# A change to a kernel

A Trainium2 kernel in Tile for eight cores. Each change is traced through the code before it is run; then its result is given, and at the end why.

## The inputs

From the reference program:

~~~python
kernel_name = 'mk_xattn_ffn_d1_seqx_r4_675066'
~~~

The reference program's inputs, by name, type and shape, before any split over the cores:

~~~text
x: bfloat16 [8, 256, 512]
ctx_2048: bfloat16 [8, 256, 512]
L0_xattn_Wq: bfloat16 [512, 512]
L0_xattn_bq: bfloat16 [512]
L0_xattn_Wkv: bfloat16 [512, 1024]
L0_xattn_bkv: bfloat16 [1024]
L0_xattn_Wp: bfloat16 [512, 512]
L0_xattn_bp: bfloat16 [512]
L0_ffn_w_gating: bfloat16 [2, 512, 2048]
L0_ffn_w_linear: bfloat16 [2048, 512]
~~~

## The kernel

This version passes the check below. Lines that stand in the diff are not repeated here, as marked.

~~~python
import math
import concourse.bass as bass
import concourse.masks as masks
from concourse import mybir
DT = mybir.dt
AF = mybir.ActivationFunctionType
ALU = mybir.AluOpType
AX = mybir.AxisListType
BF, F32, F16, I16, U16, U8 = DT.bfloat16, DT.float32, DT.float16, DT.int16, DT.uint16, DT.uint8
ET = mybir.EngineType
LN255 = math.log(255.0)
RND16 = float(2.0**30)
BIG = 3.0e38
BANK = 2048
H3 = "p (h d) -> p h d"
def input_shard_spec():
    c8 = ("core_a", "core_b", "hbm")
    return {
        "x": (c8, None, None),
        "ctx_2048": (c8, None, None),
        "L0_ffn_w_gating": (None, None, c8),
        "L0_ffn_w_linear": (c8, None),
    }
def kernel(tc, ins, outs):
    nc = tc.nc
    out = outs[0]
    x, ctx = ins["x"], ins["ctx_2048"]
    Wq, bq = ins["L0_xattn_Wq"], ins["L0_xattn_bq"]
    Wkv, bkv = ins["L0_xattn_Wkv"], ins["L0_xattn_bkv"]
    Wp, bp = ins["L0_xattn_Wp"], ins["L0_xattn_bp"]
    Wg, Wl = ins["L0_ffn_w_gating"], ins["L0_ffn_w_linear"]
    scale = 1.0 / math.sqrt(32.0)
    with (
        tc.sbuf_pool(name="const", bufs=1) as cp,
        tc.sbuf_pool(name="work", bufs=2) as wp,
        tc.sbuf_pool(name="pp", bufs=3) as p3,
        tc.psum_pool(name="ps", bufs=1) as ps,
    ):
        count = [0]
        def bank(b, n=1, dt=F32):
            count[0] += 1
            return ps.tile([128, n * BANK // (2 if dt == BF else 4)], dt, name=f"bk{count[0]}", offset=b * BANK)
        def w4(w):
            return w[:].rearrange("p (a c) -> p a c", a=4)
        ctx_sb = cp.tile([128, 2, 512], BF, name="ctx_sb", tag="x10")
        x_sb = cp.tile([128, 2, 512], BF, name="x_sb")
        wk_sb = cp.tile([128, 2048], BF, name="wk_sb", tag="wk")
        wv_sb = cp.tile([128, 2048], BF, name="wv_sb", tag="wv")
        wq_sb = cp.tile([128, 2048], BF, name="wq_sb", tag="wq")
        wp_sb = cp.tile([128, 4, 512], BF, name="wp_sb")
        bkv_sb = cp.tile([128, 1024], BF, name="bkv_sb")
        bq_sb = cp.tile([128, 512], BF, name="bq_sb")
        bp_sb = cp.tile([128, 512], BF, name="bp_sb")
        for b_sb in (bkv_sb, bq_sb, bp_sb):
            nc.vector.memset(b_sb[:], 0.0)
        wgr = cp.tile([128, 2048], BF, name="wgr", tag="wgr")
        wlr = cp.tile([128, 2, 512], BF, name="wlr")
        nc.sync.dma_start(out=ctx_sb[:], in_=ctx[0].rearrange("(t p) c -> p t c", p=128))
# ... lines 59 to 68 stand in the diff
        nc.sync.dma_start(out=bp_sb[0:1, :], in_=bp[None, :])
        kt = [cp.tile([128, 8, 256], BF, name=f"kt{g}") for g in range(4)]
        vall = cp.tile([128, 8, 2, 512], BF, name="vall")
        vmx_all = cp.tile([128, 8, 4], F32, name="vmx_all")
        wg_all = cp.tile([128, 8, 2048], BF, name="wg_all")
        wl_all = cp.tile([128, 8, 1024], BF, name="wl_all")
        y0_all = nc.dram_tensor("y0_all", [8, 128, 512], BF)
        y1_all = cp.tile([128, 8, 512], BF, name="y1_all")
        wga = wg_all[:].rearrange("p r (u a f) -> p r u a f", u=2, a=4)
        wla = wl_all[:].rearrange("p r (b c) -> p r b c", b=2)
        idb = cp.tile([128, 128], BF, name="idb")
        ones = cp.tile([128, 256], BF, name="ones")
        mhalf = cp.tile([128, 1], F32, name="mhalf")
        l255 = cp.tile([128, 1], F32, name="l255")
        qz = [cp.tile([128, 4, 256], BF, name=f"qz{j}") for j in range(4)]
        dens = [cp.tile([128, 16, 4], F32, name=f"den{t}") for t in range(2)]
        with tc.collective(
            replica_groups=[list(range(8))],
            shared_outs=[t[:] for t in (*kt, vall, vmx_all, wg_all, wl_all, y1_all)] + [y0_all[:, :, :]],
            sems=10,
        ) as cc:
            arrivals = []
            def send(dst, src, k, pat="R p f -> S p R f"):
                inc = cc.remote_dma_broadcast_einops(dst, src, remote_sem=cc.sems[k], repeat=pat)
                return lambda: arrivals.append(cc.wait_inc(cc.sems[k], inc, acquire=[dst]))
            def ln_stats(src):
                st = wp.tile([128, 6], F32, name="st")
                nc.vector.bn_stats(out=st[:], in_=src)
# ... lines 97 to 103 stand in the diff
            def e4m3_bits(d):
                du = d.bitcast(U16)
                nc.vector.tensor_scalar(out=du, in0=du, scalar1=RND16, scalar2=-RND16, op0=ALU.add, op1=ALU.add)
            def e4m3_up(d):
                nc.vector.tensor_scalar(out=d, in0=d.bitcast(F16), scalar1=2.0**8, scalar2=None, op0=ALU.mult)
            def proj(dst, aT, w_sb, b_ap):
                for a in range(4):
                    nc.tensor.matmul(dst, lhsT=aT[:, a, :], rhs=w_sb[:, a, :], start=(a == 0), stop=False)
                nc.tensor.matmul(dst, lhsT=ones[:, 0:128], rhs=b_ap, start=False, stop=True)
            def transpose4(dst, src):
                for a in range(4):
                    nc.tensor.transpose(dst[:, a], src[:, a * 128:(a + 1) * 128], idb[:])
            with tc.manual_schedule(engines={ET.PE, ET.DVE, ET.Activation, ET.Pool}):
                dm = cp.tile([128, 512], BF, name="dm")
                nc.vector.memset(dm[:], 0.0)
                nc.vector.memset(ones[:], 0.0)
                nc.vector.memset(ones[0:1, :], 1.0)
                nc.vector.memset(mhalf[:], -0.5)
                nc.vector.memset(l255[:], LN255)
                masks.make_identity(nc, idb[:])
                for t in range(2):
                    nc.gpsimd.memset(dens[t][:], 0.0)
                for j in range(4):
                    nc.vector.memset(qz[j][:].rearrange("p a c -> p (a c)").bitcast(DT.uint32), 0)
                scratch = bank(7)
                def spin(n):
                    for _ in range(n):
                        nc.tensor.matmul(scratch[:], lhsT=dm[:, 0:128], rhs=dm[:], start=True, stop=True)
                spin(7)
                ctxT = cp.tile([128, 4, 256], BF, name="ctxT", tag="ctxT")
                pc = bank(1, 1, BF)[:].rearrange("p (a t q) -> p a t q", a=4, t=2)
                for t in range(2):
                    transpose4(pc[:, :, t], ctx_sb[:, t])
# ... lines 137 to 142 stand in the diff
                pk0 = bank(2)[:, 0:256].rearrange("p (t c) -> p t c", t=2)
                for t in range(2):
                    proj_cols(pk0[:, t], cv[:, :, t], wk_sb, bkv_sb, 0, 128)
# ... lines 146 to 152 stand in the diff
                    st = wp.tile([128, 6], F32, name="st")
                    nc.vector.bn_stats(out=st[:], in_=x_sb[:, t, :])
                    nc.vector.bn_aggr(out=mv[:, t], in_=st[:])
                ve = cp.tile([128, 2], F32, name="xve")
                nc.vector.tensor_scalar(out=ve[:], in0=mv[:, :, 1], scalar1=1e-5, scalar2=None, op0=ALU.add)
                xrs = cp.tile([128, 2], F32, name="xrs")
                nc.gpsimd.tensor_tensor(out=xrs[:], in0=ve[:], in1=mhalf[:].to_broadcast([128, 2]), op=ALU.pow)
                xT = cp.tile([128, 4, 256], BF, name="xT")
                xv = xT[:].rearrange("p a (t q) -> p a t q", t=2)
                px = [bank(5, 1, BF)[:, 0:512].rearrange("p (a q) -> p a q", a=4), bank(6, 1, BF)[:, 0:512].rearrange("p (a q) -> p a q", a=4)]
                def x_norm(t):
                    nc.vector.tensor_scalar(out=xn[:, t, :], in0=x_sb[:, t, :], scalar1=mv[:, t, 0:1], scalar2=xrs[:, t:t + 1], op0=ALU.subtract, op1=ALU.mult)
                    transpose4(px[t], xn[:, t])
                    nc.scalar.copy(xv[:, :, t], px[t])
                def quant(name, src, n, floor, f=None):
                    mx = wp.tile([128, n], F32, name=name + "mx")
                    nc.vector.tensor_reduce(out=mx[:], in_=src, axis=AX.X, op=ALU.max, apply_absolute_value=True)
                    sc = wp.tile([128, n], F32, name=name + "sc")
                    nc.vector.tensor_scalar(out=sc[:], in0=mx[:], scalar1=1.0 / 127.0, scalar2=floor, op0=ALU.mult, op1=ALU.max)
                    rc = wp.tile([128, n], F32, name=name + "rc")
                    nc.vector.reciprocal(rc[:], sc[:])
                    if f is not None:
                        s2 = wp.tile([128, n], F32, name=name + "s2")
                        nc.vector.tensor_scalar(out=s2[:], in0=sc[:], scalar1=f, scalar2=None, op0=ALU.mult)
                        sc = s2
                    return sc, rc
                def bc(a, n):
                    return a.unsqueeze(2).to_broadcast([128, n, 32])
                kd0 = cp.tile([128, 2, 128], BF, name="kd0")
                ki0 = cp.tile([128, 2, 128], I16, name="ki0")
                k0v = "p t (h d) -> p (t h) d"
                pk0h = pk0.rearrange(k0v, d=32)
                ksc, krc = quant("k0", pk0h, 8, 1e-8)
                x_norm(0)
                nc.vector.tensor_tensor(out=ki0[:].rearrange(k0v, d=32), in0=pk0h, in1=bc(krc[:], 8), op=ALU.mult)
                nc.vector.tensor_tensor(out=kd0[:].rearrange(k0v, d=32), in0=ki0[:].rearrange(k0v, d=32), in1=bc(ksc[:], 8), op=ALU.mult)
                ktl = cp.tile([128, 4, 256], BF, name="ktl", tag="ktl")
                pkt0 = bank(1, 1, BF)[:, 0:256].rearrange("p (t q) -> p t q", t=2)
                for t in range(2):
                    nc.tensor.transpose(pkt0[:, t], kd0[:, t], idb[:])
# ... lines 193 to 213 stand in the diff
                def v_proj(i):
                    for g in (2 * i, 2 * i + 1):
                        for a in range(4):
                            nc.tensor.matmul(pv[i][:, g % 2], lhsT=w4(wv_sb)[:, a, g * 128:(g + 1) * 128], rhs=ctxT[:, a, :], start=(a == 0), stop=False)
                        nc.tensor.matmul(pv[i][:, g % 2], lhsT=bkv_sb[:, 512 + g * 128:512 + (g + 1) * 128], rhs=ones[:, 0:256], start=False, stop=True)
                    nc.scalar.copy(vsb[:, 2 * i:2 * i + 2], pv[i])
                pqt0 = bank(7, 1, BF)[:, 0:128]
                nc.tensor.transpose(pqt0, qd0, idb[:])
# ... lines 222 to 239 stand in the diff
                        for g in range(3):
                            nc.tensor.transpose(pkt[:, g, t], kd[:, t, g * 128:(g + 1) * 128], idb[:])
# ... lines 242 to 249 stand in the diff
                def q0_rest():
                    T[0]["qd"] = q_quant("q0r", T[0]["q"], 12)
                def q0_turn():
# ... lines 253 to 283 stand in the diff
                    t, h = divmod(u, 16)
                    g, j = divmod(h, 4)
                    pm = p3.tile([128, 4], F32, name="pm")
                    tiles = []
# ... lines 288 to 294 stand in the diff
                                             rhs=kt[g][:, 2 * (c0 + c):2 * (c0 + c) + 2, :].rearrange("p r k -> p (r k)"), start=True, stop=True)
                        nc.vector.tensor_reduce(out=pm[:, i:i + 1], in_=s[:], axis=AX.X, op=ALU.min)
                        for e in slots.get((u, i), ()):
                            e()
                    state[u] = pm, tiles
                def finish_unit(u):
                    t, h = divmod(u, 16)
                    pm, tiles = state.pop(u)
                    n = len(tiles)
                    bias = p3.tile([128, 1], F32, name="bias")
                    junk = p3.tile([128, 4], F32, name="junk")
# ... lines 306 to 312 stand in the diff
                            in_=s[:].rearrange("p (r b w) -> p r b w", b=2, w=128),
                            func=AF.Exp, scale=-1.0, bias=bias[:], accum_out=dens[t][:, h, i:i + 1])
                    return pu
                def turn_p(pu):
                    pT = p3.tile([128, 8, 128], U16, name="pT", bufs=4)
                    tr = nc.sync.dma_start(out=pT[:], in_=pu[:].rearrange("p r w b -> p (r w b)").bitcast(U16), transpose=True)
                    if not first_tr:
                        first_tr.append(tr)
                        for w in arrivals:
                            tc.add_manual_dep(tr.ins, w.ins.name, mybir.DependencyInfo(mybir.DependencyClass.Sync, mybir.DependencyReason.DATA), reason="remote writes end before crossbar transposes")
                    return pT
                def cast(pT, parts=None):
                    pb = p3.tile([128, 8, 128, 2], BF, name="pb", bufs=3)
                    for eng, a, b in parts or [(nc.gpsimd.tensor_copy, 0, 8)]:
                        eng(pb[:, a:b].rearrange("p r q b -> p (r q b)"), pT[:, a:b].rearrange("p r q -> p (r q)").bitcast(U8))
                    return pb
                def pvs(u, pb):
                    t, h = divmod(u, 16)
                    if t not in o_tiles:
                        o_tiles[t] = bank(0)
                    for k in range(16):
# ... lines 334 to 344 stand in the diff
                    T[t]["on"] = on
                def turn_pe(t, src, b):
                    T[t]["pt"] = bank(b, 1, BF)[:, 0:512].rearrange("p (a q) -> p a q", a=4)
                    transpose4(T[t]["pt"], T[t][src])
                def turn_copy(t, dst):
                    T[t][dst] = wp.tile([128, 4, 128], BF, name="turn")
                    nc.vector.tensor_copy(T[t][dst][:], T[t]["pt"])
                def project(t, b):
                    T[t]["ap"] = bank(b)
                    proj(T[t]["ap"][:], T[t]["oT"], wp_sb, bp_sb[:])
                def residual(t):
                    x1 = cp.tile([128, 2, 512], BF, name=f"x1_{t}", tag=f"x1{t}")[:].rearrange("p a b -> p (a b)").bitcast(F32)
                    nc.vector.tensor_tensor(out=x1, in0=T[t]["ap"][:], in1=x_sb[:, t, :], op=ALU.add)
                    T[t]["x1"] = x1
# ... lines 359 to 374 stand in the diff
                                             rhs=T[t]["x2T"][:, a], start=(a == 0), stop=(a == 3))
                    return gp
                gsb = cp.tile([128, 2048], BF, name="gsb", tag="wk")
# ... lines 378 to 385 stand in the diff
                    for f in fs:
                        nc.tensor.matmul(yp[:], lhsT=acts[t][:, f], rhs=wla[:, f // 2, f % 2, :], start=(f == 0), stop=(f == 15))
                    return yp
                def emit_y(t, yp):
                    y = wp.tile([128, 512], BF, name="y")
                    nc.vector.tensor_tensor(out=y[:], in0=yp[:], in1=T[t]["x1"], op=ALU.add)
                    T[t]["y"] = y
                def send_y(t):
                    if t == 0:
                        send(y0_all[:, :, :], T[t]["y"][:], 8, "R p f -> S R p f")()
                        nc.sync.dma_start(out=out[:, 0:128, :], in_=y0_all[:, :, :])
                    else:
                        w1 = send(y1_all[:], T[t]["y"][:], 9)
                        tc.add_manual_dep(cc.last_trigger.ins, arrivals[-1].ins.name, mybir.DependencyInfo(mybir.DependencyClass.Sync, mybir.DependencyReason.DATA), reason="transposes of all cores end before writes into their SBUF")
                        w1()
                        nc.sync.dma_start(out=out[:, 128:256, :].rearrange("r p c -> p r c"), in_=y1_all[:])
                def v_scale():
                    vm = cp.tile([128, 4], F32, name="vm")
                    nc.vector.tensor_reduce(out=vm[:], in_=vmx_all[:].rearrange("p r g -> p g r"), axis=AX.X, op=ALU.max)
                    vs = cp.tile([128, 4], F32, name="vs")
                    nc.vector.tensor_scalar(out=vs[:], in0=vm[:], scalar1=1.0 / 127.0, scalar2=1e-8, op0=ALU.mult, op1=ALU.max)
                    vr = cp.tile([128, 4], F32, name="vr")
                    nc.vector.reciprocal(vr[:], vs[:])
# ... lines 409 to 416 stand in the diff
                    for t in range(2):
                        for g in range(4):
                            nc.tensor.transpose(pvt[:, t, g * 128:(g + 1) * 128], T[0]["vd"][:, g, t * 128:(t + 1) * 128], idb[:])
                    vl = cp.tile([128, 2, 512], BF, name="vl", tag="ktl")
                    nc.scalar.copy(vl[:], pvt)
                    wait_v = send(vall[:].rearrange("p r t c -> p r (t c)"), vl[:].rearrange("p t c -> p (t c)"), 7)
                    late[0]()
                    late[2]()
                    wait_v()
                def q1_proj():
# ... lines 427 to 468 stand in the diff
                for u in range(32):
                    pus[u] = finish_unit(u)
                    for e in head[u]:
                        e()
                    if u + 1 < 32:
                        fill(u + 1)
                    for v in range(32):
                        if tr_at[v] == u:
                            pTs[v] = turn_p(pus.pop(v))
# ... lines 478 to 490 stand in the diff
                nc.scalar.activation(out=gsb[:], in_=gsb[:], func=AF.Gelu_apprx_tanh)
# ... lines 492 to 526 stand in the diff
                emit_y(1, yp1)
                send_y(1)
~~~

## The check

Each version is built for the chip and then run in the instruction-level simulator with its race detector on. The run must end, and the outputs must be finite and agree with the reference within bounds. A version can fail by a data race, a semaphore race, a deadlock, NaN or inf, wrong values, a read of memory that it has not written, or a refusal by the build. The simulator fills memory that was never written with NaN and refuses most reads of bytes that still belong to an earlier tile. Tile gives a tile its slot at its first write; tiles of one tag take their slots in the order in which the code first writes them, while other ready work may be reordered; a deadlock over slots is found when the kernel is built.

## Change 1, to the kernel above

~~~diff
--- before.py
+++ after.py
@@ -59,10 +59,10 @@
         nc.scalar.dma_start(out=w4(wk_sb), in_=Wkv[:, 0:512].rearrange("(a p) c -> p a c", p=128))
         nc.sync.dma_start(out=x_sb[:], in_=x[0].rearrange("(t p) c -> p t c", p=128))
         nc.scalar.dma_start(out=bkv_sb[0:1, :], in_=bkv[None, :])
+        for u in range(2):
+            nc.sync.dma_start(out=wgr[:, u * 1024:(u + 1) * 1024].rearrange("p (a f) -> p a f", a=4), in_=Wg[u].rearrange("(a p) f -> p a f", p=128))
         nc.sync.dma_start(out=w4(wq_sb), in_=Wq[:, :].rearrange("(a p) c -> p a c", p=128))
         nc.scalar.dma_start(out=bq_sb[0:1, :], in_=bq[None, :])
-        for u in range(2):
-            nc.sync.dma_start(out=wgr[:, u * 1024:(u + 1) * 1024].rearrange("p (a f) -> p a f", a=4), in_=Wg[u].rearrange("(a p) f -> p a f", p=128))
         nc.sync.dma_start(out=w4(wv_sb), in_=Wkv[:, 512:1024].rearrange("(a p) c -> p a c", p=128))
         nc.sync.dma_start(out=wlr[:], in_=Wl[:, :].rearrange("(b p) c -> p b c", p=128))
         nc.sync.dma_start(out=wp_sb[:], in_=Wp[:, :].rearrange("(a p) c -> p a c", p=128))
@@ -97,7 +97,7 @@
                 mv = wp.tile([128, 2], F32, name="mv")
                 nc.vector.bn_aggr(out=mv[:], in_=st[:])
                 ve = wp.tile([128, 1], F32, name="ve")
-                nc.vector.tensor_scalar(out=ve[:], in0=mv[:, 1:2], scalar1=1e-5, scalar2=None, op0=ALU.add)
+                nc.vector.tensor_scalar(out=ve[:], in0=mv[:, 1:2], scalar1=1e-5, scalar2=2.0**16, op0=ALU.add, op1=ALU.mult)
                 rs = wp.tile([128, 1], F32, name="rs")
                 nc.gpsimd.tensor_tensor(out=rs[:], in0=ve[:], in1=mhalf[:], op=ALU.pow)
                 return mv, rs
@@ -137,6 +137,8 @@
                 cv = ctxT[:].rearrange("p a (t q) -> p a t q", t=2)
                 nc.vector.tensor_copy(cv[:, :, 0], pc[:, :, 0])
                 nc.scalar.copy(cv[:, :, 1], pc[:, :, 1])
+                wgf, wlf = wgr[:], wlr[:].rearrange("p b c -> p (b c)")
+                nc.scalar.mul(wgf.bitcast(F16), wgf, 2.0**-8)
                 spin(3)
                 def proj_cols(dst, aT, w_sb, b_sb, c0, c1):
                     proj(dst, aT, w4(w_sb)[:, :, c0:c1], b_sb[:, c0:c1])
@@ -146,7 +148,6 @@
                 pkr = [bank(3 + t)[:, 0:384] for t in range(2)]
                 for t in range(2):
                     proj_cols(pkr[t], cv[:, :, t], wk_sb, bkv_sb, 128, 512)
-                wgf, wlf = wgr[:], wlr[:].rearrange("p b c -> p (b c)")
                 xn = cp.tile([128, 2, 512], BF, name="xn", tag="x11")
                 mv = cp.tile([128, 2, 2], F32, name="xmv")
                 for t in range(2):
@@ -193,21 +194,20 @@
                 nc.scalar.copy(ktl[:, 0].rearrange("p (t q) -> p t q", t=2), pkt0)
                 waits = [send(kt[0][:], ktl[:, 0], 0)]
                 waits[0]()
-                def q_quant(name, pq, n):
+                def q_quant(name, pq, n, eng=None):
                     sc, rc = quant(name, pq.rearrange(H3, d=32), n, 1e-8 / scale, -scale)
                     qi = cp.tile([128, 512], I16, name=name + "i", tag="qi")[:, 0:n * 32]
                     nc.vector.tensor_tensor(out=qi.rearrange(H3, d=32), in0=pq.rearrange(H3, d=32), in1=bc(rc[:], n), op=ALU.mult)
                     qd = cp.tile([128, 512], BF, name=name + "d", tag="qd")[:, 0:n * 32]
-                    nc.vector.tensor_tensor(out=qd.rearrange(H3, d=32), in0=qi.rearrange(H3, d=32), in1=bc(sc[:], n), op=ALU.mult)
+                    (eng or nc.vector).tensor_tensor(out=qd.rearrange(H3, d=32), in0=qi.rearrange(H3, d=32), in1=bc(sc[:], n), op=ALU.mult)
                     return qd
-                nc.scalar.mul(wlf.bitcast(F16), wlf, 2.0**-8)
                 x_norm(1)
+                e4m3_bits(wgf)
+                nc.scalar.mul(wgf, wgf.bitcast(F16), 2.0**8)
+                late = [send(wg_all[:], wgf, 5)]
                 pq0 = bank(7)[:, 0:128]
                 proj_cols(pq0, xv[:, :, 0], wq_sb, bq_sb, 0, 128)
                 qd0 = q_quant("q0", pq0, 4)
-                e4m3_bits(wlf)
-                nc.scalar.mul(wlf, wlf.bitcast(F16), 2.0**8)
-                late = [send(wl_all[:], wlf, 6)]
                 pv = [bank(b)[:].rearrange("p (g k) -> p g k", g=2) for b in (5, 0)]
                 vsb = cp.tile([128, 4, 256], F32, name="vsb")
                 vmx = cp.tile([128, 4], F32, name="vmx")
@@ -222,18 +222,15 @@
                 v_proj(0)
                 for j in range(4):
                     nc.vector.tensor_copy(qz[j][32 * j:32 * j + 32, 0, 0:128], pqt0[32 * j:32 * j + 32])
-                nc.scalar.mul(wgf.bitcast(F16), wgf, 2.0**-8)
-                krs = [quant("kr0", pkr[0].rearrange(H3, d=32), 12, 1e-8)]
+                krs = [quant(f"kr{t}", pkr[t].rearrange(H3, d=32), 12, 1e-8) for t in range(2)]
                 ki = cp.tile([128, 2, 384], I16, name="ki")
                 kd = cp.tile([128, 2, 384], BF, name="kd")
                 def k_int(t):
                     nc.vector.tensor_tensor(out=ki[:, t].rearrange(H3, d=32), in0=pkr[t].rearrange(H3, d=32), in1=bc(krs[t][1][:], 12), op=ALU.mult)
                     nc.gpsimd.tensor_tensor(out=kd[:, t].rearrange(H3, d=32), in0=ki[:, t].rearrange(H3, d=32), in1=bc(krs[t][0][:], 12), op=ALU.mult)
                 def k_rest():
-                    krs.append(quant("kr1", pkr[1].rearrange(H3, d=32), 12, 1e-8))
                     k_int(0)
                     k_int(1)
-                    e4m3_bits(wgf)
                 def k_send():
                     pkt = bank(0, 1, BF)[:, 0:768].rearrange("p (g t q) -> p g t q", g=3, t=2)
                     for t in range(2):
@@ -242,8 +239,10 @@
                     nc.scalar.copy(ktl[:, 1:4].rearrange("p g (t q) -> p g t q", t=2), pkt)
                     for g in range(1, 4):
                         waits.append(send(kt[g][:], ktl[:, g], g))
-                    nc.scalar.mul(wgf, wgf.bitcast(F16), 2.0**8)
-                    late.append(send(wg_all[:], wgf, 5))
+                def wl_round():
+                    e4m3_bits(wlf)
+                    nc.scalar.mul(wlf, wlf.bitcast(F16), 2.0**8)
+                    late.append(send(wl_all[:], wlf, 6))
                 def q0_proj():
                     T[0]["q"] = bank(0)[:, 0:384]
                     proj_cols(T[0]["q"], xv[:, :, 0], wq_sb, bq_sb, 128, 512)
@@ -253,31 +252,27 @@
                     T[0]["pq"] = bank(0, 1, BF)[:, 0:384].rearrange("p (g q) -> p g q", g=3)
                     for g in range(3):
                         nc.tensor.transpose(T[0]["pq"][:, g], T[0]["qd"][:, g * 128:(g + 1) * 128], idb[:])
-                def q0_place():
+                qts = cp.tile([128, 4, 128], BF, name="qts")
+                def q_place(t, g0):
+                    nc.vector.tensor_copy(qts[:, g0:4], T[t]["pq"])
                     for j in range(4):
-                        nc.vector.tensor_copy(qz[j][32 * j:32 * j + 32, 1:4, 0:128], T[0]["pq"][32 * j:32 * j + 32])
-                def q_turn(qd, b):
-                    pt = bank(b, 1, BF)[:, 0:512].rearrange("p (g q) -> p g q", g=4)
-                    transpose4(pt, qd)
-                    return pt
-                def q_place(t, pt, js, eng):
-                    for j in js:
-                        eng(qz[j][32 * j:32 * j + 32, :, t * 128:(t + 1) * 128], pt[32 * j:32 * j + 32])
+                        nc.gpsimd.tensor_copy(qz[j][32 * j:32 * j + 32, g0:4, t * 128:(t + 1) * 128], qts[32 * j:32 * j + 32, g0:4])
                 def v_max():
                     nc.vector.tensor_reduce(out=vmx[:], in_=vsb[:], axis=AX.X, op=ALU.max, apply_absolute_value=True)
                     late.append(send(vmx_all[:], vmx[:], 4))
                 def arrive():
-                    for w in (waits[1], late[1], waits[2], waits[3]):
+                    for w in (late[1], waits[1], waits[2], waits[3]):
                         w()
-                pv_at = {u: max(11 + math.ceil(0.69 * u), u + 3) for u in range(32)}
+                pv_at = {u: max(8 + math.ceil(0.7 * u), u + 3) for u in range(32)}
                 SWITCH = pv_at[15]
+                b0 = SWITCH + 1
                 def pieces(u):
                     if u < SWITCH:
                         return [((1, 4)[u % 2], 0, 2), ((6, 3)[u % 2], 2, 1), (7, 3, 1)], (2, 0, 1)
                     ring = (1, 2, 7, 4, 5, 3) if SWITCH % 2 == 0 else (4, 5, 7, 1, 2, 3)
                     r = (ring[(4 * (u - SWITCH) + i) % 6] for i in range(4))
                     return [(b, c, 1) for c, b in enumerate(r)], (0, 1, 2, 3)
-                state, slots = {}, {}
+                state, slots, mid = {}, {}, {}
                 first_tr = []
                 o_tiles = {}
                 def fill(u):
@@ -288,7 +283,7 @@
                     for i, (b, c0, n) in enumerate(pieces(u)[0]):
                         s = bank(b, n)
                         tiles.append((s, c0, n))
-                        for _ in range((2 if u < pv_at[0] else 1) if i == 1 else 0):
+                        for _ in range((2 if u < pv_at[0] else 1) if i == 1 and u < b0 + 4 else 0):
                             nc.tensor.matmul(s[:, 0:512], lhsT=dm[:, 0:128], rhs=dm[:], start=True, stop=True)
                         for c in range(n):
                             nc.tensor.matmul(s[:, c * 512:(c + 1) * 512], lhsT=qz[j][:, g, t * 128:(t + 1) * 128],
@@ -306,7 +301,9 @@
                     nc.vector.tensor_tensor_reduce(out=junk[:, 0:n], in0=pm[:, 0:n], in1=l255[:].to_broadcast([128, n]), scale=1.0,
                                                    scalar=BIG, op0=ALU.add, op1=ALU.min, accum_out=bias[:])
                     pu = p3.tile([128, 8, 128, 2], U8, name="pu", bufs=11)
-                    for i in pieces(u)[1]:
+                    for k, i in enumerate(pieces(u)[1]):
+                        if k == 1 and u in mid:
+                            mid[u]()
                         s, c0, m = tiles[i]
                         nc.scalar.activation(
                             out=pu[:, 2 * c0:2 * (c0 + m)].rearrange("p r w b -> p r b w"),
@@ -334,11 +331,14 @@
                         nc.tensor.matmul(o_tiles[t][:, h * 32:(h + 1) * 32], lhsT=pb[:, k // 2, :, k % 2],
                                          rhs=vall[:, k // 2, k % 2, h * 32:(h + 1) * 32], start=(k == 0), stop=(k == 15))
                 T = [{}, {}]
-                def normalize(t):
+                def denominators(t):
                     dt_ = wp.tile([128, 16], F32, name="dt_")
                     nc.vector.tensor_reduce(out=dt_[:], in_=dens[t][:], axis=AX.X, op=ALU.add)
                     rd = wp.tile([128, 16], F32, name="rd")
                     nc.vector.reciprocal(rd[:], dt_[:])
+                    T[t]["rd"] = rd
+                def normalize(t):
+                    rd = T[t]["rd"]
                     on = wp.tile([128, 512], BF, name="on")
                     nc.vector.tensor_tensor(out=on[:].rearrange(H3, d=32), in0=o_tiles[t][:].rearrange(H3, d=32),
                                             in1=rd[:].unsqueeze(2).to_broadcast([128, 16, 32]), op=ALU.mult)
@@ -359,16 +359,14 @@
                     T[t]["ln"] = ln_stats(x1)
                 def ln2(t):
                     mv, rs = T[t]["ln"]
-                    rs8 = wp.tile([128, 1], F32, name="rs8")
-                    nc.vector.tensor_scalar(out=rs8[:], in0=rs[:], scalar1=2.0**-8, scalar2=None, op0=ALU.mult)
                     xq = wp.tile([128, 512], BF, name="xq")
-                    nc.vector.tensor_scalar(out=xq[:].bitcast(F16), in0=T[t]["x1"], scalar1=mv[:, 0:1], scalar2=rs8[:], op0=ALU.subtract, op1=ALU.mult)
+                    nc.vector.tensor_scalar(out=xq[:].bitcast(F16), in0=T[t]["x1"], scalar1=mv[:, 0:1], scalar2=rs[:], op0=ALU.subtract, op1=ALU.mult)
                     e4m3_bits(xq[:])
                     e4m3_up(xq[:])
                     T[t]["xq"] = xq
-                def hidden(t, u, f4, b):
-                    gp = bank(b)
-                    for i in range(4):
+                def hidden(t, u, f4, b, parts=range(4), gp=None):
+                    gp = gp or bank(b)
+                    for i in parts:
                         f = f4 * 4 + i
                         for a in range(4):
                             nc.tensor.matmul(gp[:, i * 128:(i + 1) * 128], lhsT=wga[:, f // 2, u, a, (f % 2) * 128:(f % 2) * 128 + 128],
@@ -378,8 +376,8 @@
                 usb = cp.tile([128, 2048], BF, name="usb", tag="wv")
                 act_tiles = [cp.tile([128, 2048], BF, name="act0", tag="wq"), cp.tile([128, 2048], BF, name="act1", tag="wgr")]
                 acts = [a[:].rearrange("p (i q) -> p i q", q=128) for a in act_tiles]
-                def hidden_out(uf, gp, eng):
-                    eng((gsb, usb)[uf[0]][:, uf[1] * 512:(uf[1] + 1) * 512], gp[:])
+                def hidden_out(uf, gp, eng, a=0, b=512):
+                    eng((gsb, usb)[uf[0]][:, uf[1] * 512 + a:uf[1] * 512 + b], gp[:, a:b])
                 def down(t, b, fs, yp=None):
                     if yp is None:
                         yp = bank(b)
@@ -409,8 +407,9 @@
                     vi = cp.tile([128, 4, 256], I16, name="vi", tag="ctxT")
                     vd = cp.tile([128, 4, 256], BF, name="vd")
                     for g in range(4):
-                        nc.gpsimd.tensor_scalar(out=vi[:, g], in0=vsb[:, g], scalar1=vr[:, g:g + 1], scalar2=None, op0=ALU.mult)
-                        nc.gpsimd.tensor_scalar(out=vd[:, g], in0=vi[:, g], scalar1=vs[:, g:g + 1], scalar2=None, op0=ALU.mult)
+                        nc.scalar.activation(out=vi[:, g], in_=vsb[:, g], func=AF.Copy, scale=vr[:, g:g + 1])
+                    for g in range(4):
+                        nc.scalar.activation(out=vd[:, g], in_=vi[:, g], func=AF.Copy, scale=vs[:, g:g + 1])
                     T[0]["vd"] = vd
                 def v_send():
                     pvt = bank(0, 1, BF)[:].rearrange("p (t c) -> p t c", t=2)
@@ -427,42 +426,46 @@
                     T[1]["pq"] = bank(0)
                     proj(T[1]["pq"][:], xv[:, :, 1], w4(wq_sb), bq_sb[:])
                 def q1_quant():
-                    T[1]["qd"] = q_quant("q1", T[1]["pq"][:], 16)
+                    T[1]["qd"] = q_quant("q1", T[1]["pq"][:], 16, nc.gpsimd)
                 def q1_turn():
-                    T[1]["pt"] = q_turn(T[1]["qd"], 0)
+                    T[1]["pq"] = bank(0, 1, BF)[:, 0:512].rearrange("p (g q) -> p g q", g=4)
+                    transpose4(T[1]["pq"], T[1]["qd"])
                 head = {u: [] for u in range(33)}
                 last = {u: [] for u in range(33)}
                 slots[0, 1] = [lambda: v_proj(1)]
-                head[0] += [k_rest, v_max]
-                last[0].append(k_send)
-                last[0].append(arrive)
+                head[0] += [k_rest, v_max, lambda: nc.scalar.mul(wlf.bitcast(F16), wlf, 2.0**-8)]
+                last[0] += [k_send, arrive]
                 last[1].append(q0_proj)
-                head[2].append(v_scale)
-                head[2].append(q0_rest)
+                head[1].append(wl_round)
+                head[2] += [v_scale, q0_rest]
                 slots[3, 1] = [q0_turn]
-                head[3].append(q0_place)
-                last[3].append(q1_proj)
-                head[4].append(q1_quant)
-                last[4].append(q1_turn)
-                head[5].append(lambda: q_place(1, T[1]["pt"], (0, 1), nc.vector.tensor_copy))
-                head[6].append(lambda: q_place(1, T[1]["pt"], (2, 3), nc.scalar.copy))
-                last[6].append(v_send)
+                slots[3, 2] = [lambda: q_place(0, 1)]
+                last[3].append(v_send)
+                last[4].append(q1_proj)
+                slots[6, 0] = [q1_quant]
+                slots[7, 1] = [q1_turn]
+                slots[7, 2] = [lambda: q_place(1, 0)]
                 M = 6
-                b0 = pv_at[15] + 1
                 order = [(u, f4) for u in range(2) for f4 in range(4)]
-                early = 31 - (b0 + 2)
-                head[b0].append(lambda: normalize(0))
-                slots[b0 + 1, 0] = [lambda: turn_pe(0, "on", M)]
-                slots[b0 + 1, 2] = [lambda: turn_copy(0, "oT")]
-                slots[b0 + 1, 3] = [lambda: project(0, M)]
-                head[b0 + 1].append(lambda: residual(0))
-                head[b0 + 2].append(lambda: ln2(0))
-                slots[b0 + 3, 1] = [lambda: turn_pe(0, "xq", M)]
-                slots[b0 + 3, 3] = [lambda: turn_copy(0, "x2T")]
-                for i in range(early):
-                    last[b0 + 2 + i].append(lambda i=i: T[0].update(gp=hidden(0, *order[i], M)))
-                    head[b0 + 3 + i].append(lambda i=i: hidden_out(order[i], T[0]["gp"], (nc.scalar.copy, nc.vector.tensor_copy)[i % 2]))
-                tr_at = {u: max(u, 8 + u // 2) for u in range(32)}
+                head[b0] += [lambda: denominators(0), lambda: normalize(0)]
+                slots[b0 + 1, 2] = [lambda: turn_pe(0, "on", M)]
+                slots[b0 + 1, 3] = [lambda: turn_copy(0, "oT")]
+                slots[b0 + 2, 1] = [lambda: project(0, M)]
+                slots[b0 + 2, 2] = [lambda: residual(0)]
+                slots[b0 + 3, 0] = [lambda: ln2(0)]
+                slots[b0 + 3, 3] = [lambda: turn_pe(0, "xq", M)]
+                head[b0 + 3].append(lambda: turn_copy(0, "x2T"))
+                early = 0
+                for u in range(b0 + 4, min(32, b0 + 12)):
+                    uf = order[early]
+                    slots.setdefault((u, 2), []).append(lambda uf=uf: T[0].update(gp=hidden(0, *uf, M, (0,))))
+                    slots.setdefault((u, 3), []).append(lambda uf=uf: hidden(0, *uf, M, (1, 2, 3), T[0]["gp"]))
+                    if early % 2:
+                        head[u].append(lambda uf=uf: hidden_out(uf, T[0]["gp"], nc.vector.tensor_copy))
+                    else:
+                        mid[u] = lambda uf=uf: hidden_out(uf, T[0]["gp"], nc.scalar.copy)
+                    early += 1
+                tr_at = {u: max(u, 7 + u // 2) for u in range(32)}
                 cast_at = {u: pv_at[u] - 1 for u in range(32)}
                 pus, pTs, pbs = {}, {}, {}
                 fill(0)
@@ -478,13 +481,20 @@
                         if cast_at[v] == u:
                             pbs[v] = cast(pTs.pop(v))
                         if pv_at[v] == u:
-                            pvs(v, pbs.pop(v))
+                            if v < 16 or u >= 30:
+                                pvs(v, pbs.pop(v))
+                            else:
+                                slots.setdefault((u + 2, 1), []).append(lambda v=v: pvs(v, pbs.pop(v)))
                     for e in last[u]:
                         e()
                 rest = order[early:]
                 for v in range(32):
                     if v in pus:
                         pTs[v] = turn_p(pus.pop(v))
+                warm = bank(7)
+                def spin_tail(n):
+                    for _ in range(n):
+                        nc.tensor.matmul(warm[:], lhsT=dm[:, 0:128], rhs=dm[:], start=True, stop=True)
                 outs_ = [(uf, hidden(0, *uf, (1, 2, 3, 4)[i % 4])) for i, uf in enumerate(rest)]
                 for uf, gp in outs_:
                     hidden_out(uf, gp, nc.vector.tensor_copy)
@@ -492,35 +502,42 @@
                 for v in pTs:
                     parts = {30: [(nc.vector.tensor_copy, 0, 8)],
                              31: [(nc.gpsimd.tensor_copy, 0, 3), (nc.vector.tensor_copy, 3, 5), (nc.scalar.copy, 5, 8)]}.get(v)
+                    if v == 31:
+                        denominators(1)
                     pbs[v] = cast(pTs[v], parts)
                 for v in sorted(pbs):
+                    spin_tail({29: 2, 30: 5, 31: 8}.get(v, 0))
                     pvs(v, pbs[v])
+                spin_tail(2)
                 a0 = act_tiles[0][:]
-                nc.vector.tensor_tensor(out=a0, in0=gsb[:], in1=usb[:], op=ALU.mult)
                 normalize(1)
                 turn_pe(1, "on", 2)
+                spin_tail(2)
+                turn_copy(1, "oT")
+                nc.vector.tensor_tensor(out=a0, in0=gsb[:], in1=usb[:], op=ALU.mult)
+                project(1, 3)
                 nc.vector.tensor_scalar(out=a0.bitcast(F16), in0=a0, scalar1=2.0**-8, scalar2=None, op0=ALU.mult)
-                turn_copy(1, "oT")
-                project(1, 3)
+                residual(1)
                 e4m3_bits(a0)
                 e4m3_up(a0)
-                residual(1)
-                yp0 = down(0, 5, range(16))
-                emit_y(0, yp0)
                 ln2(1)
+                yp0 = down(0, 5, range(8))
                 turn_pe(1, "xq", 4)
                 turn_copy(1, "x2T")
-                send_y(0)
                 yp1 = None
                 for f4 in range(4):
                     gp = hidden(1, 0, f4, (1, 2)[f4 % 2])
                     gl = gsb[:, f4 * 512:(f4 + 1) * 512]
                     nc.scalar.activation(out=gl, in_=gp[:], func=AF.Gelu_apprx_tanh)
-                    up = hidden(1, 1, f4, (5, 6)[f4 % 2])
+                    up = hidden(1, 1, f4, (3, 6)[f4 % 2])
                     av = act_tiles[1][:, f4 * 512:f4 * 512 + 512]
                     nc.vector.scalar_tensor_tensor(out=av.bitcast(F16), in0=up[:], scalar=2.0**-8, in1=gl, op0=ALU.mult, op1=ALU.mult)
                     e4m3_bits(av)
                     e4m3_up(av)
+                    if f4 == 0:
+                        yp0 = down(0, 5, range(8, 16), yp0)
+                        emit_y(0, yp0)
+                        send_y(0)
                     if f4 > 0:
                         yp1 = down(1, 7, range(4 * f4 - 4, 4 * f4), yp1)
                 yp1 = down(1, 7, range(12, 16), yp1)
~~~

### Trace

1. Hunks, in order.
- Loads: the `wgr` DMAs move ahead of `wq_sb`.
- `ln_stats`: `ve` gains `* 2.0**16`.
- Setup: `wgf`, `wlf` and the first `wgf` scaling move earlier. The `wgf` send becomes `late[0]`; `wlf` moves to `wl_round`.
- `q_quant` takes an engine; both `krs` are computed up front.
- `qts` (1 KiB) is new, with Pool writes into `qz`; `arrive` is reordered.
- `pv_at`, `tr_at`, `b0`, `mid` and dummy matmuls change.
- `normalize` is split; `ln2` loses `rs8`; `hidden` is split into parts.
- `v_scale` moves to ScalarE.
- The head/last/slots tables change, and pvs for units from 16 on may be delayed.
- Tail: `warm` in bank 7, reordered steps, `down(0)` in two halves.

2. Early weights. Is `wgf` read before its load, or its three steps reordered? `wgf` is now bound just before `nc.scalar.mul(wgf.bitcast(F16), wgf, 2.0**-8)`, and the DMA into `wgr` is traced earlier. `e4m3_bits(wgf)`, the multiplication by 2^8 and the send follow in that order. For `wlf`, the last lambda in `head[0]` scales; `wl_round` in `head[1]` rounds, scales back and sends. Both chains are complete.

3. Does an index into `late` now name the wrong send? `late[0]` is wg on semaphore 5. `v_max` in `head[0]` appends `late[1]` (semaphore 4), and `wl_round` in `head[1]` appends `late[2]` (semaphore 6). `arrive` in `last[0]` uses 1; `v_send` in `last[3]` uses 0 and 2. Every entry exists when called, each has its own semaphore, and every wait follows its trigger in the text on all cores. `k_send` precedes `arrive` in `last[0]`, so `waits[1..3]` exist too.

4. LayerNorm scale: (var+1e-5)·65536 to the power -0.5 is rs/256, exactly the old `rs8`. The only printed caller is `residual`, and only `ln2` consumes its rs. The input norm has its own `xve`. Values agree.

5. K quantization. `krs` reads banks 3 and 4 (`pkr`). `k_int` reads them again in `head[0]`. Fill(0) uses 1-2, 6, 7; fill(1), which takes 4-5 and 3, is traced after `head[0]`. No early overwrite. Names `kr0…` and `kr1…` are the former ones.

6. Q placement. Fill(u) runs in trip u-1. Trip 1 ends with `q0_proj` in bank 0. In trip 2 `head[2]` quantizes, then fill(3) transposes at i=1 and calls `q_place(0, 1)` at i=2. The source is [128,3,128], and `qts[:, 1:4]` matches. Pool copies `qts` to `qz`, both SBUF, so the Trainium skill's ban on GpSimd touching PSUM is respected. Unit 4 is the first with g=1; fill(4) comes in trip 3. In time.
For t=1: `q1_proj` is in `last[4]`, quantization in fill(6), transpose and placement in fill(7), with all four groups written. Unit 16 is the first reader. Pool's `tensor_tensor` has SBUF inputs `qi` and `sc` only. Tile orders the reuse of `qts`, `qi` and `qd`.

7. Bank 0 in sequence: `v_proj(1)`, `k_send`, `q0_proj`, `q0_turn`, `v_send` (trip 3), `q1_proj` (trip 4), `q1_turn` (trip 6), then `o_tiles[0]` at `pv_at[0]` = 8. Each has its consumer traced before the next writer; the last is `q_place(1, 0)` in trip 6.

8. `v_scale`: eight activations with `func=AF.Copy` and a [128,1] fp32 scale, output int16 then bf16. Is a pointer scale legal with Copy? The Trainium skill's ScalarE page gives `func(scale * in + bias)` with scale as a per-partition pointer; its table page mentions special operand handling for Copy without details. Int16 rounding on this engine is not spelled out either. A residual risk, with no fault in the printed lines. `vi` takes `ctxT`'s slot after `v_proj(1)` has read it. `vd` is read by `v_send` in trip 3.

9. Schedule numbers. `pv_at`: 0→8, 1→9, 2→10, 15→19, 16→20, 17→20, 18→21, 19→22, 20→23, 28→31, 29→32. SWITCH=19, b0=20. `tr_at`: 0→7, 10→12, 11→12, 15→15, 31→31. `cast_at[0]`=7 equals `tr_at[0]`, and the transpose loop precedes the cast in a trip. By trip 7 all arrivals (last at trip 3) are listed for the first transpose's dependency.

10. Slots. `pT` has 4: at trip 12 units 0-11 are transposed and only 0-5 were cast by trip 11. Can that lock? The transposes wait on SP, which is not in `manual_schedule`; the casts of 6 and 7 on Pool need only their own earlier `pT` and `pb`, so slots free up. `pu` has 11: pu 23 needs transpose 12, which needs cast 8 (trip 13). Holds.

11. Delayed pvs. Units 16 and 17 go to fill(22), trip 21; 18 to fill(23). `pb` has 3: cast 19 (trip 21) needs pvs 16, traced earlier in trip 21 by fill(22). Cast 20 (trip 22) needs pvs 17, done. Later casts at v+2 need pvs(v-3) at trip v+1. Unit 26, `pv_at` 29, goes to fill(31) in trip 30; 27 runs directly in trip 30; 28 in trip 31; 29, 30 and 31 remain for the tail with exactly three buffers. None is dropped. `normalize(0)` in `head[20]` reads bank 0 after pvs 15 and before pvs 16 claims it.

12. Bank 6 after unit 18: the ring is (4,5,7,1,2,3). Turn at (21,2), project (22,1), residual (22,2), ln2 (23,0), turn (23,3), copy in `head[23]`, then hidden from fill(24). For u=24..31, eight pieces: even ones leave by `mid[u]` on ScalarE, odd by `head[u]` on VectorE, and both follow fill(u).
Could `mid` lock? PE's last score of unit u needs the ring entry six back, unit u-1 piece 1, which precedes `mid[u]` on ScalarE. No cycle. The next hidden tile waits on the previous `hidden_out`, traced in the preceding trip. `rest` is empty, and gsb and usb are full.
In `hidden`, part 0 finishes its group before parts 1-3 start, so clearing of bank bits hurts nothing. `gp or bank(b)` needs the tile object to be truthy; no printed line contradicts it.

13. Tail. `denominators(1)` comes after all exps and before `normalize(1)`. `warm` in bank 7 has its last spin before `down(1, 7, …)`. yp0 stays in bank 5 between halves; hidden uses 1, 2, 3, 6, and `turn_pe` uses 4. Project's bank 3 is read by `residual(1)` before the first `up`. `start` remains at f=0 and `stop` at f=15. `send_y(0)` precedes `send_y(1)`, so `arrivals[-1]` is still y0's wait.

14. Space: const about 148 KiB with `qts`, the p3 pool 42, work about 8, and a few of small tiles: near 200 KiB of the roughly 208 usable. It fits.

15. No failure was found. The riskiest new access is the delayed pvs 16 writing bank 0 after `normalize(0)`. It closes by `slots.setdefault((u + 2, 1), [])`, whose deferred pvs runs in trip 21, after `head[20]`. What remains is the Copy activation with a pointer scale and int16 output. The forecast is a pass.

Verdict before the run: it passes the check (chance of passing: 82 in 100).

### Result

The version passed the check.

## Why change 1 passed

A near version deadlocked:

~~~text
concourse.bass_interp.DeadlockException: Deadlock detected!
Tile pb_1225 (needed by I-1226, InstTensorCopy from kernel.py::324) is waiting for a slot of tag 'pb' (without tag= or offset=, a tile's tag is its name) of pool 'pp' (bufs=3); all of that tag's slots are held by pb_1158, pb_1184, pb_1186.
Tile pT_1271 (needed by I-1272, InstDmaTransposeAnt from kernel.py::315) is waiting for a slot of tag 'pT' (without tag= or offset=, a tile's tag is its name) of pool 'pp' (bufs=4); all of that tag's slots are held by pT_1103, pT_1160, pT_1188, pT_1227.
If the tiles on a line above must be live at the same time, raise bufs= for their tag or give some of them another tag.
[cut]
~~~

From that version to this one (the hunks that bear on the fault; 9 others are left out):

~~~diff
--- before.py
+++ after.py
@@ -264,5 +264,5 @@
                     for w in (late[1], waits[1], waits[2], waits[3]):
                         w()
-                pv_at = {u: max(9 + math.ceil(0.7 * u), u + 3) for u in range(32)}
+                pv_at = {u: max(8 + math.ceil(0.7 * u), u + 3) for u in range(32)}
                 SWITCH = pv_at[15]
                 b0 = SWITCH + 1
@@ -455,15 +457,14 @@
                 head[b0 + 3].append(lambda: turn_copy(0, "x2T"))
                 early = 0
-                for u in range(b0 + 4, 31):
+                for u in range(b0 + 4, min(32, b0 + 12)):
                     uf = order[early]
                     slots.setdefault((u, 2), []).append(lambda uf=uf: T[0].update(gp=hidden(0, *uf, M, (0,))))
-                    slots.setdefault((u, 3), []).append(lambda uf=uf: hidden(0, *uf, M, (1, 2), T[0]["gp"]))
-                    slots.setdefault((u + 1, 0), []).append(lambda uf=uf: hidden(0, *uf, M, (3,), T[0]["gp"]))
+                    slots.setdefault((u, 3), []).append(lambda uf=uf: hidden(0, *uf, M, (1, 2, 3), T[0]["gp"]))
                     if early % 2:
-                        slots[u + 1, 0].append(lambda uf=uf: hidden_out(uf, T[0]["gp"], nc.vector.tensor_copy))
+                        head[u].append(lambda uf=uf: hidden_out(uf, T[0]["gp"], nc.vector.tensor_copy))
                     else:
-                        mid[u + 1] = lambda uf=uf: hidden_out(uf, T[0]["gp"], nc.scalar.copy)
+                        mid[u] = lambda uf=uf: hidden_out(uf, T[0]["gp"], nc.scalar.copy)
                     early += 1
-                tr_at = {u: max(u, 8 + u // 2) for u in range(32)}
+                tr_at = {u: max(u, 7 + u // 2) for u in range(32)}
                 cast_at = {u: pv_at[u] - 1 for u in range(32)}
                 pus, pTs, pbs = {}, {}, {}
@@ -481,8 +482,8 @@
                             pbs[v] = cast(pTs.pop(v))
                         if pv_at[v] == u:
-                            if u < SWITCH or u == 31:
+                            if v < 16 or u >= 30:
                                 pvs(v, pbs.pop(v))
                             else:
-                                slots.setdefault((u + 1, 1), []).append(lambda v=v: pvs(v, pbs.pop(v)))
+                                slots.setdefault((u + 2, 1), []).append(lambda v=v: pvs(v, pbs.pop(v)))
                     for e in last[u]:
                         e()
~~~

The easiest place to break is the deferral of `pvs` into `slots`. In trip u, `fill(u + 1)` runs before the loop over v that registers deferred work, so an entry under `(u + 1, 1)` is added after its only reader has run. The passing line uses `(u + 2, 1)`, which `fill(u + 2)` reads in trip u+1. `v < 16 or u >= 30` runs `pvs` at once in the trips whose key would be 32 or more, which no fill reads.

The near version used `(u + 1, 1)` from SWITCH = 20 on. Its `pv_at` gives 15→20, 16→21, 17→21, 18→22. The deferred `pvs` stayed in `pbs` and would have run only in the tail. Casts of 15, 16 and 17 filled the three `pb` slots, and the cast of 18 needed a fourth. The message shows this: `pb_1225` waits on `pb_1158`, `pb_1184`, `pb_1186`. Likely these are units 18, 15, 16 and 17, since 16 and 17 are cast in one trip. The four `pT` slots then fill with units 18 to 21, likely, because 18 cannot be cast.

The rule, a slot is free only after all its tile's accesses, comes from Tile's release and the message. In the passing version each cast finds `pvs(v-3)` traced earlier.

The trace in hindsight. The forecast was right. Step 11 decided it: it followed units 16 to 31 through `fill(u + 2)` and the three `pb` buffers, and its numbers hold on recount. Step 15 closed the riskiest access only as an order after `normalize(0)`.

Step 9 is false in "the transpose loop precedes the cast in a trip": one loop over v holds both, so in trip 12 the casts of 6 and 7 precede the transposes of 10 and 11. Step 12 is false in "traced in the preceding trip": `hidden` for u and `hidden_out` for u-1 are both traced in trip u-1.

The pass settles, for the build and simulator, step 8's Copy with pointer scale and int16 output, and step 12's guess about `gp or bank(b)`. Neither was run on a chip.

To carry over. When a loop registers deferred work under a trip's key, check that the reader of that key runs after the registration, and that late keys still have a reader. Then recount the tile slots that the deferred reads keep occupied.
